# A change to a kernel

A Trainium2 kernel in raw Bass. Each change is traced through the code before it is run; then its result is given, and at the end why.

## The inputs

From the reference program:

~~~python
kernel_name = 'mk_conv_attn_hybrid_d2_conv_nhwc256_r4_9e0107'
~~~

The reference program's inputs, by name, type and shape:

~~~text
x: float32 [8, 56, 56, 64]
L0_conv_W1: float32 [32, 64, 4]
L0_conv_B1: float32 [32, 4]
L0_conv_G1: float32 [32, 4]
L0_conv_Be1: float32 [32, 4]
L0_conv_M1: float32 [32, 4]
L0_conv_V1: float32 [32, 4]
L0_conv_W2: float32 [32, 3, 3, 4, 4]
L0_conv_B2: float32 [32, 4]
L0_conv_G2: float32 [32, 4]
L0_conv_Be2: float32 [32, 4]
L0_conv_M2: float32 [32, 4]
L0_conv_V2: float32 [32, 4]
L0_conv_W3: float32 [32, 4, 64]
L0_conv_B3: float32 [32, 64]
L0_conv_G3: float32 [32, 64]
L0_conv_Be3: float32 [32, 64]
L0_conv_M3: float32 [32, 64]
L0_conv_V3: float32 [32, 64]
L1_attn_ln_gamma: float32 [64]
L1_attn_ln_beta: float32 [64]
L1_attn_f_in_proj_w: float32 [256, 64]
L1_attn_f_conv_w: float32 [128, 1, 4]
L1_attn_f_conv_b: float32 [128]
L1_attn_f_x_proj_w: float32 [48, 128]
L1_attn_f_dt_proj_w: float32 [128, 16]
L1_attn_f_dt_proj_b: float32 [128]
L1_attn_f_A_log: float32 [128, 16]
L1_attn_f_D: float32 [128]
L1_attn_f_out_proj_w: float32 [64, 128]
L1_attn_b_in_proj_w: float32 [256, 64]
L1_attn_b_conv_w: float32 [128, 1, 4]
L1_attn_b_conv_b: float32 [128]
L1_attn_b_x_proj_w: float32 [48, 128]
L1_attn_b_dt_proj_w: float32 [128, 16]
L1_attn_b_dt_proj_b: float32 [128]
L1_attn_b_A_log: float32 [128, 16]
L1_attn_b_D: float32 [128]
L1_attn_b_out_proj_w: float32 [64, 128]
L1_ffn_Wr: float32 [64, 8]
L1_ffn_br: float32 [8]
L1_ffn_ln_g: float32 [8, 64]
L1_ffn_ln_b: float32 [8, 64]
L1_ffn_W1: float32 [8, 64, 256]
L1_ffn_b1: float32 [8, 256]
L1_ffn_W2: float32 [8, 256, 64]
L1_ffn_b2: float32 [8, 64]
~~~

## The kernel

This version passes the check below. Parts that the changes do not touch are left out, as marked.

~~~python
import concourse.bass as bass
from concourse import mybir
from contextlib import ExitStack
F32 = mybir.dt.float32
BF16 = mybir.dt.bfloat16
ALU = mybir.AluOpType
ACT = mybir.ActivationFunctionType
AX = mybir.AxisListType
NB, HH, WW, C = 8, 56, 56, 64
TOK = HH * WW
ROWS = 8
CH = ROWS * WW
NCH = TOK // CH
TT = 112
KT = CH // TT
NT = TOK // TT
PATHS, PD = 32, 4
PW = WW + 2
ZP = PATHS * C // 128
DI, DS, DR, TAPS = 128, 16, 16, 4
EX, HID = 8, 256
MT = EX * HID // 128
# ... lines 23 to 28 stand in the diff
    with ctx:
        def sb(name, shape, dt=F32):
            return ctx.enter_context(nc.sbuf_tensor(name, shape, dt))
        sems = []
        def sem(name):
            s = ctx.enter_context(nc.semaphore(name))
            sems.append(s)
# ... lines 36 to 52 stand in the diff
        bnb = sb("bnb", [128, 18])
        bnbe = sb("bnbe", [128, 18])
        nb3 = sb("nb3", [128, ZP])
        sum_b3 = sb("sum_b3", [128, 1])
# ... lines 57 to 75 left out
        br = sb("br", [TT, EX])
        x_tok = sb("x_tok", [TT, NT, C])
        res = sb("res", [TT, NT, C])
        xn = sb("xn", [128, TOK + 6])
# ... lines 80 to 87 stand in the diff
        tmp = sb("tmp", [TT, 3, KT, C])
        xnt = sb("xnt", [TT, 2, KT, 2, C])
        stat = sb("stat", [TT, 2, 8, KT])
        sq2 = sb("sq2", [TT, NT])
        dtv = sb("dtv", [DI, 2, CH])
        dtu = sb("dtu", [DI, 2, CH])
        sp = sb("sp", [DI, 4, CH])
        bct = sb("bct", [TT, KT, 3, 2 * DS], BF16)
        bcr = sb("bcr", [TT, KT, 2 * DS])
        bc3 = sb("bc3", [96, 2, CH], BF16)
        dA = sb("dA", [DI, 3, CH])
        dBu = sb("dBu", [DI, 2, CH])
# ... lines 100 to 105 stand in the diff
        lg = sp[0:TT, :, :].rearrange("p a b -> p (a b)").rearrange("p (i n e) -> p i n e", n=NT, e=EX)
        l1 = sb("l1", [TT, 8, NT])
        wgt = sb("wgt", [TT, NT, EX])
        wgt3 = sb("wgt3", [TT, NT, 3, EX], BF16)
        wT = sb("wT", [3 * EX, 2, CH], BF16)
        yw = dA
# ... lines 112 to 115 left out
        we1r = zs[0][:, 0:MT * 128].rearrange("p (m h) -> p m h", m=MT)
        outb = dBu[0:TT, :, :].rearrange("p a b -> p (a b)")[:, 0:2 * KT * C].rearrange("p (i k c) -> p i k c", k=KT, c=C)
        ps = [ctx.enter_context(nc.psum_tensor(f"ps{i}", [128, 512], F32)) for i in range(8)]
        x_dram = T["x"].rearrange("b h w c -> b (h w) c").rearrange("b (n p) c -> b p n c", p=TT)
        o_dram = T["out"].rearrange("b h w c -> b (h w) c").rearrange("b (n p) c -> b p n c", p=TT)
        s_load = sem("s_load")
        s_prep = sem("s_prep")
# ... lines 123 to 129 stand in the diff
                 (pick_w_small, "pick_w")]
        for d in range(2):
            LOADS += [(wx[d], f"wx{d}"), (tapw[d], f"tapw{d}"), (wz[d], f"wz{d}"), (wdt_a[d], f"wdt_a{d}"),
                      (wdt_b[d], f"wdt_b{d}"), (wbc[d], f"wbc{d}"), (wo[d], f"wo{d}"), (dvec[d], f"dvec{d}")]
        with nc.Block() as block:
            @block.sync
            def _(sp_):
                for tile, name in LOADS:
# ... lines 138 to 143 stand in the diff
                pool.memset(h1[:, :], 0.0).then_inc(s_pool, 1)
                pool.memset(xn[:, :], 0.0).then_inc(s_pool, 1)
                pool.wait_ge(s_pool, 1)
                pool.wait_ge(s_prep, 1)
                nc.gpsimd.tensor_tensor(bnv[:, :], bnv[:, :], half_pow[:, :], ALU.pow).then_inc(s_pool, 1)
            @block.scalar
            def _(act):
                act.wait_ge(s_load, 16 * len(LOADS))
                for d in range(2):
                    nc.scalar.activation(dvec[d][:, 3:3 + DS], dvec[d][:, 3:3 + DS], ACT.Exp).then_inc(s_act, 1)
            @block.vector
            def _(dve):
                step = [0]
                def then(ins):
                    step[0] += 1
                    ins.then_inc(s_prep, 1)
                    dve.wait_ge(s_prep, step[0])
                V = nc.vector
                dve.wait_ge(s_load, 16 * len(LOADS))
# ... lines 163 to 184 stand in the diff
                dve.wait_ge(s_pe, 1)
                for d in range(2):
                    then(V.tensor_copy(wdt[d][:, :], ps[d][:, 0:DI]))
                then(V.tensor_tensor(be1[:, :], be1[:, :], ps[2][:, 0:MT], ALU.add))
                for e in range(EX):
                    then(V.tensor_scalar(we1[:, 2 * e:2 * e + 2, :], we1[:, 2 * e:2 * e + 2, :],
                                         lng[:, e:e + 1], None, ALU.mult))
                then(V.tensor_copy(we1s[0][:, :, :], we1))
# ... lines 193 to 196 left out
                then(V.tensor_copy(we1s[2][C:128, :, :], we1s[0][C:128, :, :]))
                then(V.tensor_copy(pick_w[:, :, :], pick_w_small[:, :].unsqueeze(2).to_broadcast([3 * EX, EX, C])))
            @block.tensor
            def _(pe):
                pe.wait_ge(s_load, 16 * len(LOADS))
                for d in range(2):
                    nc.tensor.matmul(ps[d][:, 0:DI], wdt_a[d][:, :], wdt_b[d][:, :], start=True, stop=True)
                for m in range(MT):
# ... lines 205 to 220 stand in the diff
        xn_tok, xn_ps, xn_sb = sem("xn_tok"), sem("xn_ps"), sem("xn_sb")
        b_ps, b_sb = sem("b_ps"), sem("b_sb")
        dt_ps, bc_ps, bc_tok, bcT_ps, bcT_sb = (sem(n) for n in ("dt_ps", "bc_ps", "bc_tok", "bcT_ps", "bcT_sb"))
        c_ch, dt_x, dt_e, dt_y, dt_l, dt_ok = (sem(n) for n in ("c_ch", "dt_x", "dt_e", "dt_y", "dt_l", "dt_ok"))
        bb_ps, cb_ps, a_ok, cb_ok = sem("bb_ps"), sem("cb_ps"), sem("a_ok"), sem("cb_ok")
        bu_ok, h_ok, hc_ok, st_ok, y_acc = (sem(n) for n in ("bu_ok", "h_ok", "hc_ok", "st_ok", "y_acc"))
        y_tok, yT_ps, yz_ok, st0 = sem("y_tok"), sem("yT_ps"), sem("yz_ok"), sem("st0")
        o_ps, d_ch, d_tok, dT_ps, dT_sb, lg_ps, lg_ok = (sem(n) for n in
            ("o_ps", "d_ch", "d_tok", "dT_ps", "dT_sb", "lg_ps", "lg_ok"))
        dp_a, dp_r = sem("dp_a"), sem("dp_r")
        e_req, e_ok, w_ok = sem("e_req"), sem("e_ok"), sem("w_ok")
# ... lines 232 to 245 stand in the diff
            link(V.tensor_tensor(tmp[:, 2], xc, xc, ALU.mult))
# ... lines 247 to 257 stand in the diff
                count[0] += 1
                ins.then_inc(s, 1)
                dve.wait_ge(s, count[0])
# ... lines 261 to 263 left out
        def chunk_of(k):
            return k // 2 if k % 2 == 0 else NCH - 1 - k // 2
        with nc.Fori(0, NB) as img:
# ... lines 267 to 273 stand in the diff
                        i = c % 2
                        pool.wait_ge(pw_req, 2 * c + 1)
                        nc.gpsimd.tensor_tensor(stat[:, i, 2, :], stat[:, i, 1, :], half_pow[0:TT, 0:KT], ALU.pow)\
                            .then_inc(pw_done, 1)
                        pool.wait_ge(pw_req, 2 * c + 2)
                        nc.gpsimd.tensor_tensor(stat[:, i, 4, :], stat[:, i, 3, :], half_pow[0:TT, 0:KT], ALU.pow)\
                            .then_inc(pw_done, 1)
                @block.tensor
                def _(pe):
                    def first(c):
# ... lines 284 to 289 stand in the diff
                        last.then_inc(xT_ps, 1)
                        pe.wait_ge(xT_sb, c + 1)
                        if c:
                            pe.wait_ge(h1_sb, c)
# ... lines 294 to 359 stand in the diff
                    A = nc.scalar
                    def evac_x(c):
                        act.wait_ge(xT_ps, c + 1)
                        if c >= 2:
                            act.wait_ge(h1_ps, c - 1)
                        A.activation(xT[:, c % 2, :], ps[0][0:C, 0:CH], ACT.Copy).then_inc(xT_sb, 1)
                        act.wait_ge(h1_ps, c + 1)
                        A.activation(h1v[:, 1 + c * ROWS:1 + (c + 1) * ROWS, 1:1 + WW],
                                     ps[1][:, 0:CH].rearrange("p (r w) -> p r w", w=WW), ACT.Relu,
                                     bias=bnb[:, 0:1], scale=bng[:, 0:1]).then_inc(h1_sb, 1)
# ... lines 370 to 442 stand in the diff
                    for i in range(2 * STEPS):
                        c, d, z = i // 4, (i // 2) % 2, i % 2
                        t0 = c * CH
# ... lines 446 to 448 left out
                        if z:
                            nc.tensor.matmul(bank, wz[d][:, :], xn[0:C, t0 + 3:t0 + 3 + CH], start=True, stop=True)\
                                .then_inc(b_ps, 1)
                        else:
                            at = t0 + 3 * d
# ... lines 454 to 457 left out
                def _(act):
                    for i in range(2 * STEPS):
# ... lines 460 to 464 left out
                        else:
                            nc.scalar.activation(u[d][:, c * CH:(c + 1) * CH], ps[i % 8][:, 0:CH], ACT.Silu,
                                                 bias=dvec[d][:, 0:1]).then_inc(b_sb, 1)
# ... lines 468 to 471 left out
            with nc.Block() as block:
                @block.tensor
                def _(pe):
                    def prep(k):
# ... lines 476 to 482 left out
                        for j in range(KT):
                            last = nc.tensor.matmul(ps[1][0:TT, 32 * j:32 * j + 32],
# ... lines 485 to 487 left out
                    def prep_T(k):
                        pe.wait_ge(bc_tok, k + 1)
                        out = ps[1][0:96, 0:CH // 2].bitcast(BF16)
                        for j in range(KT):
                            last = nc.tensor.transpose(out[:, j * TT:(j + 1) * TT],
                                                       bct[:, j].rearrange("p a b -> p (a b)"), identb[0:TT, 0:TT])
                        last.then_inc(bcT_ps, 1)
                    def fold(g):
                        k, s = g // DS, g % DS
                        pe.wait_ge(hc_ok, g + 1)
                        if s == 0 and k >= 2:
                            pe.wait_ge(y_tok, k - 1)
                        bank = ps[2 if k % 2 == 0 else 7]
                        for j in range(KT):
                            last = nc.tensor.matmul(bank[0:TT, j * 128:(j + 1) * 128],
                                                    hc[:, g % 3, j * TT:(j + 1) * TT], ident[:, :], is_transpose=True,
                                                    start=(s == 0 and j == 0), stop=(s == DS - 1 and j == KT - 1),
                                                    skip_group_check=True)
                        last.then_inc(y_acc, 1)
                    def post(k):
# ... lines 508 to 510 left out
                        for j in range(KT):
                            last = nc.tensor.transpose(ps[0][:, j * TT:(j + 1) * TT], ytok[:, j * 128:(j + 1) * 128],
# ... lines 513 to 659 left out
                def _(pool):
                    P = nc.gpsimd
# ... lines 662 to 671 left out
            with nc.Block() as block:
                @block.tensor
                def _(pe):
                    def outp(c):
                        if c >= 2:
                            pe.wait_ge(d_tok, c - 1)
                        for j in range(KT):
                            t0 = c * CH + j * TT
                            for d in range(2):
                                last = nc.tensor.matmul(ps[c % 2][0:TT, j * C:(j + 1) * C], zs[d][:, t0:t0 + TT],
                                                        wo[d][:, :], start=(d == 0), stop=(d == 1))
                        last.then_inc(o_ps, 1)
                    def route(c):
# ... lines 685 to 688 left out
                        for j in range(KT):
                            last = nc.tensor.transpose(ps[2][:, j * TT:(j + 1) * TT],
# ... lines 691 to 694 left out
                        for j in range(KT):
                            last = nc.tensor.matmul(ps[3][0:TT, (c * KT + j) * EX:(c * KT + j + 1) * EX],
                                                    xn32[:, c % 2, j * TT:(j + 1) * TT], wr[:, :],
                                                    start=True, stop=True)
                        last.then_inc(lg_ps, 1)
# ... lines 700 to 705 left out
                def _(act):
                    for c in range(NCH):
                        act.wait_ge(dT_ps, c + 1)
                        A = nc.scalar
                        cols = slice(c * CH, (c + 1) * CH)
                        A.activation(tok_parts[:, 0, cols], ps[2][:, 0:CH], ACT.Copy).then_inc(dp_a, 1)
# ... lines 712 to 714 left out
                        A.activation(xn32[:, c % 2, :], ps[2][0:C, 0:CH], ACT.Copy).then_inc(dT_sb, 1)
                        act.wait_ge(dp_r, 2 * c + 1)
                        A.activation(tok_parts[C:128, 0, cols], hc[C:128, 0, :], ACT.Copy).then_inc(dp_a, 1)
                        act.wait_ge(dp_r, 2 * c + 2)
                        A.activation(tok_parts[C:128, 1, cols], hc[C:128, 1, :], ACT.Copy).then_inc(dp_a, 1)
# ... lines 720 to 722 left out
                def _(pool):
                    for c in range(NCH):
                        i = c % 2
                        pool.wait_ge(pw_req, 2 * NCH + 2 * c + 1)
                        nc.gpsimd.tensor_tensor(stat[:, i, 2, :], stat[:, i, 1, :], half_pow[0:TT, 0:KT], ALU.pow)\
                            .then_inc(pw_done, 1)
                        pool.wait_ge(pw_req, 2 * NCH + 2 * c + 2)
                        nc.gpsimd.tensor_tensor(stat[:, i, 4, :], stat[:, i, 3, :], half_pow[0:TT, 0:KT], ALU.pow)\
                            .then_inc(pw_done, 1)
                @block.vector
                def _(dve):
                    V = nc.vector
                    link = linker(dve, d_ch)
                    for c in range(NCH):
                        n0 = c * KT
# ... lines 738 to 744 stand in the diff
                        if c >= 2:
                            dve.wait_ge(dT_ps, c - 1)
                            dve.wait_ge(dp_a, 3 * (c - 1))
                        V.tensor_tensor(xnt[:, c % 2, :, 0, :], tmp[:, 1], bc_last(st[:, 4, :], C), ALU.mult)
                        V.tensor_tensor(xnt[:, c % 2, :, 1, :], tmp[:, 1], bc_last(st[:, 4, :], C), ALU.mult)\
# ... lines 750 to 757 left out
                    dve.wait_ge(lg_ps, NCH)
                    L, eq, cand, s1, s2, t8 = (lg[:, i] for i in range(6))
# ... lines 760 to 772 left out
                    V.tensor_tensor(l1[:, 3, :], l1[:, 1, :], l1[:, 0, :], ALU.subtract).then_inc(e_req, 1)
# ... lines 774 to 787 left out
            with nc.Block() as block:
                G = NCH * MT
                @block.tensor
                def _(pe):
                    def up(g):
# ... lines 793 to 795 left out
                        for i in range(3):
                            last = nc.tensor.matmul(ps[g % 3][:, 0:CH], we1s[i][:, m, :],
# ... lines 798 to 800 left out
                    def down(g):
                        P = g // 4
# ... lines 803 to 805 left out
                        for i in range(2):
                            m = ORDER[(g + i) % MT]
                            last = nc.tensor.matmul(ps[3 + P % 2][C * i:C * i + C, 0:CH], we2[:, m, :],
# ... lines 809 to 827 left out
                    def fold(P):
                        p, c = P % PAIRS, P // PAIRS
                        pe.wait_ge(ye_dve, P + 1)
                        if p == 0 and c:
                            pe.wait_ge(o_sum, c)
                        for j in range(KT):
                            last = nc.tensor.matmul(ps[7][0:TT, j * 128:(j + 1) * 128],
                                                    yw[:, P % 3, j * TT:(j + 1) * TT], ident[:, :], is_transpose=True,
                                                    start=(p == 0 and j == 0), stop=(p == PAIRS - 1 and j == KT - 1),
                                                    skip_group_check=True)
                        last.then_inc(ye_T, 1)
# ... lines 839 to 856 left out
                def _(act):
                    def copy_w(c, i):
# ... lines 859 to 863 left out
                        else:
                            P = c * PAIRS + i - 1
# ... lines 866 to 868 left out
                    A = nc.scalar
# ... lines 870 to 881 left out
                def _(dve):
                    V = nc.vector
                    def finish(c):
# ... lines 885 to 891 left out
                        V.tensor_tensor(ob, b7[:, :, C:128], tmp[:, 0], ALU.add).then_inc(o_sum, 1)
                    for P in range(NCH * PAIRS):
# ... lines 894 to 898 left out
                        V.scalar_tensor_tensor(yw[:, P % 3, :], ps[3 + P % 2][:, 0:CH], be2[:, p:p + 1],
                                               wb[:, P % 3, :], ALU.add, ALU.mult).then_inc(ye_dve, 1)
# ... lines 901 to 904 left out
                def _(sp_):
                    for c in range(NCH):
                        sp_.wait_ge(o_sum, c + 1)
                        if c >= 2:
                            sp_.wait_ge(stored[c % 2], 16 * (c // 2))
                        sp_.dma_start(o_dram[img][:, c * KT:(c + 1) * KT, :], outb[:, c % 2])\
                            .then_inc(stored[c % 2], 16)
                    for i in range(2):
                        sp_.wait_ge(stored[i], 16 * ((NCH + 1 - i) // 2))
            for s in loop_sems:
                nc.gpsimd.sem_clear(s)
            nc.all_engine_barrier()
def _layouts(np, I):
    a = {k: np.asarray(v) for k, v in I.items()}
# ... lines 919 to 930 stand in the diff
        return np.concatenate([cv(n + "1").reshape(128, 1), cv(n + "2").reshape(128, 1), third], axis=1)
    rows = lambda n: np.repeat(cv(n + "3"), PD, axis=0)
    L["bnv"] = np.concatenate([wide("V"), rows("V")], axis=1)
    L["bng"] = np.concatenate([wide("G"), rows("G")], axis=1)
    L["bnm"], L["bnb"], L["bnbe"] = wide("M"), wide("B"), wide("Be")
    L["gb"] = np.stack([a["L1_attn_ln_gamma"], a["L1_attn_ln_beta"]], axis=1)
    for d, p in enumerate("fb"):
        m = lambda n: a[f"L1_attn_{p}_{n}"]
        inp = m("in_proj_w").transpose(1, 0)
        L[f"wx{d}"] = np.tile(inp[:, 0:DI].reshape(1, C, 1, DI), (2, 1, 2, 1)).reshape(128, 2, DI)
# ... lines 941 to 953 left out
    L["we1"] = np.tile(f("W1").transpose(1, 0, 2).reshape(C, MT, 128), (2, 1, 1))
    L["pick_w"] = np.tile(np.eye(EX, dtype=np.float32), (3, 1))
# ... lines 956 to 958 left out
    L["lng"], L["lnb"] = (np.tile(f(n).transpose(1, 0), (2, 1)) for n in ("ln_g", "ln_b"))
    L["wr"] = f("Wr")
    L["br"] = np.tile(f("br").reshape(1, EX), (TT, 1))
    return {k: np.ascontiguousarray(v) for k, v in L.items()}
def kernel(**inputs):
# ... lines 964 to 967 left out
    nc = _bacc.Bacc("TRN2", target_bir_lowering=False, num_devices=1)
    arrays, T = {}, {}
    for name, a in _layouts(_np, inputs).items():
# ... lines 971 to 976 stand in the diff
~~~

## The check

Each version is built for the chip and then run in the instruction-level simulator with its race detector on. The run must end, and the outputs must be finite and agree with the reference within bounds. A version can fail by a data race, a semaphore race, a deadlock, NaN or inf, wrong values, a read of memory that it has not written, or a refusal by the build. The simulator fills memory that was never written with NaN and refuses most reads of bytes that still belong to an earlier tile.

## Change 1, to the kernel above

~~~diff
--- before.py
+++ after.py
@@ -23,6 +23,13 @@
 LN_EPS, BN_EPS = 1e-5, 1e-3
 DT_CLAMP = 40.0
 FAR = 1.0e30
+QUADS = 4
+SLAB = (ROWS + 2) * PW
+COMBOS = (0, 1, 2, 0, 1, 0)
+W_COMBOS = (0, 0, 0, 1, 1, 2)
+ZT = 8
+ACT_J = (1, 4, 7, 9, 12, 15)
+DVE_J = tuple(j for j in range(ZP) if j not in ACT_J)
 STEPS = 2 * NCH
 def build(nc, T):
     ctx = ExitStack()
@@ -36,17 +43,19 @@
             return s
         ident = sb("ident", [128, 128])
         identb = sb("identb", [128, 128], BF16)
-        path_mask = sb("path_mask", [128, PATHS])
-        pair_mask = sb("pair_mask", [128, 8])
+        quad_mask = sb("quad_mask", [96, 8])
+        four_mask = sb("four_mask", [96, 4])
         rank8 = sb("rank8", [TT, EX])
         pick_small = sb("pick_small", [96, 2 * DS])
         pick = sb("pick", [96, 2 * DS, 128], BF16)
         half_pow = sb("half_pow", [128, 82])
         w1 = sb("w1", [C, 128])
-        w2c = sb("w2c", [128, 9, PD])
-        w2 = sb("w2", [128, 9, 128])
+        w2c = sb("w2c", [96, 3 * QUADS, PD])
+        w2 = sb("w2", [96, 3 * QUADS, 8 * PD])
         w3c = sb("w3c", [128, C])
-        w3 = sb("w3", [128, 8, C])
+        w3p = sb("w3p", [128, 3, C], BF16)
+        w3x = sb("w3x", [96, ZT, C], BF16)
+        w3 = sb("w3", [96, ZT, 4, C], BF16)
         bnv = sb("bnv", [128, 82])
         bng = sb("bng", [128, 82])
         bnm = sb("bnm", [128, 18])
@@ -80,8 +89,8 @@
         u = [sb(f"u{d}", [DI, TOK]) for d in range(2)]
         zs = [sb(f"zs{d}", [DI, TOK]) for d in range(2)]
         xT = sb("xT", [C, 2, CH])
-        h1 = sb("h1", [128, (HH + 2) * PW])
-        h1v = h1[:, :].rearrange("p (r w) -> p r w", w=PW)
+        h1 = sb("h1", [128, (HH + 2) * PW + 2])
+        h1v = h1[:, 0:(HH + 2) * PW].rearrange("p (r w) -> p r w", w=PW)
         h2 = sb("h2", [128, 2, CH])
         rz = sb("rz", [128, 4, CH])
         acc = sb("acc", [128, 2, CH])
@@ -100,6 +109,9 @@
         hs = sb("hs", [DI, 3, CH])
         cb = sb("cb", [DI, 3, CH])
         hc = sb("hc", [DI, 3, CH])
+        slab = [u[i][0:96, 0:QUADS * SLAB].rearrange("p (q n) -> p q n", q=QUADS) for i in range(2)]
+        h2p = dA[:, :, :].rearrange("p a b -> p (a b)").bitcast(BF16).rearrange("p (i a n) -> p i a n", i=2, a=3)
+        h3 = [zs[i][0:96, :].bitcast(BF16)[:, 0:ZT * CH].rearrange("p (t n) -> p t n", t=ZT) for i in range(2)]
         state = sb("state", [DI, 2, DS])
         ytok = sb("ytok", [TT, KT * 128])
         hg = rz
@@ -123,7 +135,8 @@
         s_pool = sem("s_pool")
         s_pe = sem("s_pe")
         s_act = sem("s_act")
-        LOADS = [(ident, "ident"), (path_mask, "path_mask"), (pair_mask, "pair_mask"), (rank8, "rank8"),
+        s_w3, s_w3d, s_w3x = sem("s_w3"), sem("s_w3d"), sem("s_w3x")
+        LOADS = [(ident, "ident"), (quad_mask, "quad_mask"), (four_mask, "four_mask"), (rank8, "rank8"),
                  (pick_small, "pick"), (w1, "w1"), (w2c, "w2"), (w3c, "w3"), (bnv, "bnv"), (bng, "bng"),
                  (bnm, "bnm"), (bnb, "bnb"), (bnbe, "bnbe"), (gb, "gb"), (we1, "we1"), (we2, "we2"),
                  (be1, "be1"), (be2, "be2"), (lng, "lng"), (lnb, "lnb"), (wr, "wr"), (br, "br"),
@@ -138,6 +151,13 @@
                     src, dst = T[name], tile
                     idx = tuple(slice(None) for _ in tile.shape)
                     sp_.dma_start(dst[idx], src).then_inc(s_load, 16)
+                sp_.wait_ge(s_w3, 1)
+                sp_.dma_start(T["w3_scratch"], w3p[:, :, :]).then_inc(s_w3d, 16)
+                sp_.wait_ge(s_w3d, 16)
+                for k in range(6):
+                    sp_.dma_start(w3x[16 * k:16 * k + 16, :, :],
+                                  T["w3_scratch"][:, W_COMBOS[k], :].rearrange("(t c) n -> c t n", c=16))\
+                       .then_inc(s_w3x, 16)
             @block.gpsimd
             def _(pool):
                 pool.memset(half_pow[:, :], -0.5).then_inc(s_pool, 1)
@@ -163,22 +183,31 @@
                 then(V.tensor_scalar(bnv[:, :], bnv[:, :], BN_EPS, None, ALU.add))
                 then(V.tensor_copy(identb[:, :], ident[:, :]))
                 then(V.tensor_copy(pick[:, :, :], pick_small[:, :].unsqueeze(2).to_broadcast([96, 2 * DS, 128])))
-                for t in range(9):
-                    then(V.tensor_tensor(w2[:, t, :].rearrange("p (a b) -> p a b", b=PD),
-                                         w2c[:, t, :].unsqueeze(1).to_broadcast([128, PATHS, PD]),
-                                         path_mask[:, :].unsqueeze(2).to_broadcast([128, PATHS, PD]), ALU.mult))
+                wide = [96, 3 * QUADS, 8, PD]
+                then(V.tensor_tensor(w2[:, :, :].rearrange("p t (a b) -> p t a b", b=PD),
+                                     w2c[:, :, :].unsqueeze(2).to_broadcast(wide),
+                                     quad_mask[:, :].unsqueeze(1).unsqueeze(3).to_broadcast(wide), ALU.mult))
                 dve.wait_ge(s_pool, 4)
                 then(V.tensor_tensor(bng[:, :], bng[:, :], bnv[:, :], ALU.mult))
                 then(V.tensor_tensor(w3c[:, :], w3c[:, :], bng[:, 18:82], ALU.mult))
-                then(V.tensor_tensor(w3[:, :, :], w3c[:, :].unsqueeze(1).to_broadcast([128, 8, C]),
-                                     pair_mask[:, :].unsqueeze(2).to_broadcast([128, 8, C]), ALU.mult))
+                then(V.tensor_copy(w3p[:, 0, :], w3c[:, :]))
+                then(V.tensor_tensor(w3c[:, :], w3c[:, :], w3p[:, 0, :], ALU.subtract))
+                then(V.tensor_copy(w3p[:, 1, :], w3c[:, :]))
+                then(V.tensor_tensor(w3c[:, :], w3c[:, :], w3p[:, 1, :], ALU.subtract))
+                V.tensor_copy(w3p[:, 2, :], w3c[:, :]).then_inc(s_w3, 1)
                 then(V.tensor_tensor(bnb[:, :], bnb[:, :], bnm[:, :], ALU.subtract))
                 then(V.tensor_tensor(bnb[:, :], bnb[:, :], bng[:, 0:18], ALU.mult))
                 then(V.tensor_tensor(bnb[:, :], bnb[:, :], bnbe[:, :], ALU.add))
                 then(V.tensor_scalar(nb3[:, :], bnb[:, 2:18], -1.0, None, ALU.mult))
-                then(V.reduce_sum(sum_b3[:, :], bnb[:, 2:18].rearrange("p (a b) -> p b a", b=2)[:, 0, :], axis=AX.X))
+                then(V.reduce_sum(sum_b3[:, :], bnb[:, 2:18], axis=AX.X))
+                for j in ACT_J:
+                    then(V.tensor_tensor(sum_b3[:, :], sum_b3[:, :], bnb[:, 2 + j:3 + j], ALU.subtract))
                 for d in range(2):
                     then(V.tensor_tensor(wx[d][:, :, :], wx[d][:, :, :], tapw[d][:, :, :], ALU.mult))
+                dve.wait_ge(s_w3x, 16 * 6)
+                wide = [96, ZT, 4, C]
+                then(V.tensor_tensor(w3[:, :, :, :], w3x[:, :, :].unsqueeze(2).to_broadcast(wide),
+                                     four_mask[:, :].unsqueeze(1).unsqueeze(3).to_broadcast(wide), ALU.mult))
                 dve.wait_ge(s_act, 2)
                 for d in range(2):
                     then(V.tensor_scalar(dvec[d][:, 3:3 + DS], dvec[d][:, 3:3 + DS], -1.0, None, ALU.mult))
@@ -205,16 +234,16 @@
                     last = nc.tensor.matmul(ps[2][:, m:m + 1], we1[0:C, m, :], lnb[0:C, m // 2:m // 2 + 1],
                                             start=True, stop=True)
                 last.then_inc(s_pe, 1)
-        nc.gpsimd.sem_clear(s_load)
-        nc.gpsimd.sem_clear(s_prep)
-        nc.gpsimd.sem_clear(s_pool)
-        nc.gpsimd.sem_clear(s_pe)
-        nc.gpsimd.sem_clear(s_act)
+        for s in sems:
+            nc.gpsimd.sem_clear(s)
         nc.all_engine_barrier()
         x_in = sem("x_in")
         xT_ps, xT_sb = sem("xT_ps"), sem("xT_sb")
         h1_ps, h1_sb = sem("h1_ps"), sem("h1_sb")
-        h2_ps, h2_sb = sem("h2_ps"), sem("h2_sb")
+        h2_ps, h2_p, h2_r = sem("h2_ps"), sem("h2_p"), sem("h2_r")
+        slabbed = [sem("slabbed0"), sem("slabbed1")]
+        bounced = [sem("bounced0"), sem("bounced1")]
+        arranged = [sem("arranged0"), sem("arranged1")]
         z_ps, z_dve, z_act, z_T = sem("z_ps"), sem("z_dve"), sem("z_act"), sem("z_T")
         x1_ps, x1_out = sem("x1_ps"), sem("x1_out")
         a_ch, pw_req, pw_done = sem("a_ch"), sem("pw_req"), sem("pw_done")
@@ -232,14 +261,13 @@
         wb_ps, wb_sb, up_ps, g_ok, dn, ye_dve, ye_T, o_sum, out_ok = (sem(n) for n in
             ("wb_ps", "wb_sb", "up_ps", "g_ok", "dn", "ye_dve", "ye_T", "o_sum", "out_ok"))
         stored = [sem("stored0"), sem("stored1")]
-        loop_sems = sems[5:]
+        loop_sems = sems[8:]
         def tile4(bank, n):
             return bank[0:TT, 0:KT * n].rearrange("p (k n) -> p k n", n=n)
         def bc_last(ap, n):
             return ap.unsqueeze(2).to_broadcast([ap.shape[0], ap.shape[1], n])
-        def norm_steps(dve, link, src, xc, i, pw_n):
-            V = nc.vector
-            st = stat[:, i]
+        def norm_sums(link, src, xc, i):
+            V, st = nc.vector, stat[:, i]
             link(V.reduce_sum(st[:, 0, :], src, axis=AX.X))
             link(V.tensor_scalar(st[:, 0, :], st[:, 0, :], 1.0 / C, None, ALU.mult))
             link(V.tensor_tensor(xc, src, bc_last(st[:, 0, :], C), ALU.subtract))
@@ -247,11 +275,12 @@
             link(V.reduce_sum(st[:, 5, :], tmp[:, 2], axis=AX.X))
             link(V.tensor_scalar(st[:, 5, :], st[:, 5, :], 1.0 / C, None, ALU.mult))
             V.tensor_scalar(st[:, 1, :], st[:, 5, :], LN_EPS, None, ALU.add).then_inc(pw_req, 1)
+        def norm_again(dve, link, i, pw_n):
+            V, st = nc.vector, stat[:, i]
             dve.wait_ge(pw_done, pw_n + 1)
             link(V.tensor_tensor(st[:, 3, :], st[:, 5, :], st[:, 2, :], ALU.mult))
             link(V.tensor_tensor(st[:, 3, :], st[:, 3, :], st[:, 2, :], ALU.mult))
             V.tensor_scalar(st[:, 3, :], st[:, 3, :], LN_EPS, None, ALU.add).then_inc(pw_req, 1)
-            dve.wait_ge(pw_done, pw_n + 2)
         def linker(dve, s):
             count = [0]
             def link(ins):
@@ -267,7 +296,44 @@
             with nc.Block() as block:
                 @block.sync
                 def _(sp_):
+                    def shift(c):
+                        sp_.wait_ge(h1_sb, min(c + 2, NCH))
+                        if c >= 2:
+                            sp_.wait_ge(h2_ps, c - 1)
+                        for dx in range(3):
+                            at = c * ROWS * PW + dx
+                            for q in range(QUADS):
+                                sp_.dma_start(slab[c % 2][32 * dx:32 * dx + 32, q, :],
+                                              h1[32 * q:32 * q + 32, at:at + SLAB]).then_inc(slabbed[c % 2], 16)
+                    def put(c):
+                        if c >= 2:
+                            sp_.wait_ge(arranged[c % 2], 48 * (c // 2))
+                        for a in range(3):
+                            sp_.wait_ge(h2_p, 3 * c + a + 1)
+                            sp_.dma_start(T["h2_scratch"][c % 2, a].rearrange("c t n -> t c n"), h2p[:, c % 2, a, :])\
+                               .then_inc(bounced[c % 2], 16)
+                    def arrange(c):
+                        sp_.wait_ge(bounced[c % 2], 48 * (c // 2 + 1))
+                        if c >= 2:
+                            sp_.wait_ge(z_ps, ZP * (c - 1))
+                        src = T["h2_scratch"][c % 2].rearrange("a c t n -> (a c) t n")
+                        row = 0
+                        for parts in (3, 2, 1):
+                            sp_.dma_start(h3[c % 2][row:row + 16 * parts, :, :], src[0:16 * parts])\
+                               .then_inc(arranged[c % 2], 16)
+                            row += 16 * parts
                     sp_.dma_start(x_tok[:, :, :], x_dram[img]).then_inc(x_in, 16)
+                    shift(0)
+                    shift(1)
+                    put(0)
+                    arrange(0)
+                    for c in range(NCH):
+                        if c + 1 < NCH:
+                            put(c + 1)
+                        if c + 2 < NCH:
+                            shift(c + 2)
+                        if c + 1 < NCH:
+                            arrange(c + 1)
                 @block.gpsimd
                 def _(pool):
                     for c in range(NCH):
@@ -284,6 +350,8 @@
                         pe.wait_ge(x_in, 16)
                         if c:
                             pe.wait_ge(xT_sb, c)
+                        if c >= 4:
+                            pe.wait_ge(xn_sb, c - 3)
                         for k in range(KT):
                             last = nc.tensor.transpose(ps[0][0:C, k * TT:(k + 1) * TT], x_tok[:, c * KT + k, :],
                                                        ident[0:TT, 0:TT])
@@ -294,66 +362,71 @@
                         nc.tensor.matmul(ps[1][:, 0:CH], w1[:, :], xT[:, c % 2, :], start=True, stop=True)\
                             .then_inc(h1_ps, 1)
                     def second(c):
-                        pe.wait_ge(h1_sb, min(c + 2, NCH))
+                        pe.wait_ge(slabbed[c % 2], 16 * 3 * QUADS * (c // 2 + 1))
                         if c:
-                            pe.wait_ge(h2_sb, c)
-                        for t in range(9):
-                            dy, dx = t // 3, t % 3
-                            last = nc.tensor.matmul(ps[2][:, 0:CH], w2[:, t, :],
-                                                    h1v[:, c * ROWS + dy:c * ROWS + dy + ROWS, dx:dx + WW],
-                                                    start=(t == 0), stop=(t == 8))
+                            pe.wait_ge(h2_p, 3 * c - 2)
+                        for dy in range(3):
+                            for q in range(QUADS):
+                                rows = slab[c % 2][:, q, dy * PW:(dy + ROWS) * PW]
+                                last = nc.tensor.matmul(ps[2][32 * q:32 * q + 32, 0:CH], w2[:, dy * QUADS + q, :],
+                                                        rows.rearrange("p (r w) -> p r w", w=PW)[:, :, 0:WW],
+                                                        start=(dy == 0), stop=(dy == 2))
                         last.then_inc(h2_ps, 1)
+                    def fold(c, m):
+                        n = len(ACT_J)
+                        if m < n:
+                            src = rz[:, (c * n + m) % 4, :]
+                            pe.wait_ge(z_act, c * n + m + 1)
+                        else:
+                            src = acc[:, c % 2, :]
+                            pe.wait_ge(z_dve, (c + 1) * len(DVE_J))
+                        if m == 0 and c:
+                            pe.wait_ge(x1_out, c)
+                        for k in range(KT):
+                            last = nc.tensor.matmul(ps[3][0:TT, k * 128:(k + 1) * 128], src[:, k * TT:(k + 1) * TT],
+                                                    ident[:, :], is_transpose=True, start=(m == 0 and k == 0),
+                                                    stop=(m == n and k == KT - 1), skip_group_check=True)
+                        last.then_inc(z_T, 1)
                     def third(c):
-                        def fold(m):
-                            src = rz[:, m % 4, :] if m < ZP // 2 else acc[:, c % 2, :]
-                            if m < ZP // 2:
-                                pe.wait_ge(z_act, c * ZP // 2 + m + 1)
-                            else:
-                                pe.wait_ge(z_dve, c * ZP // 2 + ZP // 2)
-                            if m == 0 and c:
-                                pe.wait_ge(x1_out, c)
-                            for k in range(KT):
-                                last = nc.tensor.matmul(ps[3][0:TT, k * 128:(k + 1) * 128],
-                                                        src[:, k * TT:(k + 1) * TT], ident[:, :], is_transpose=True,
-                                                        start=(m == 0 and k == 0), stop=(m == ZP // 2 and k == KT - 1),
-                                                        skip_group_check=True)
-                            last.then_inc(z_T, 1)
-                        pe.wait_ge(h2_sb, c + 1)
+                        pe.wait_ge(arranged[c % 2], 48 * (c // 2 + 1))
+                        m = 0
                         for j in range(ZP):
-                            g = c * ZP + j
-                            if g >= 4:
-                                pe.wait_ge(z_dve if j % 2 == 0 else z_act, (g - 4) // 2 + 1)
-                            q, jj = j // 4, j % 4
-                            nc.tensor.matmul(ps[4 + j % 4][:, 0:CH], w3[32 * q:32 * q + 32, 2 * jj:2 * jj + 2, :],
-                                             h2[32 * q:32 * q + 32, c % 2, :], start=True, stop=True,
-                                             tile_position=(32 * q, 0)).then_inc(z_ps, 1)
-                            if j % 2 == 1 and j >= 5:
-                                fold((j - 5) // 2)
-                        for m in range((ZP - 4) // 2, ZP // 2 + 1):
-                            fold(m)
+                            g = c * ZP + j - 4
+                            if g >= 0:
+                                cc, jj = g // ZP, g % ZP
+                                if jj in ACT_J:
+                                    pe.wait_ge(z_act, cc * len(ACT_J) + ACT_J.index(jj) + 1)
+                                else:
+                                    pe.wait_ge(z_dve, cc * len(DVE_J) + DVE_J.index(jj) + 1)
+                            nc.tensor.matmul(ps[4 + j % 4][:, 0:CH],
+                                             w3[:, j // 2, 2 * (j % 2):2 * (j % 2) + 2, :].rearrange("p a b -> p (a b)"),
+                                             h3[c % 2][:, j // 2, :], start=True, stop=True).then_inc(z_ps, 1)
+                            if m < len(ACT_J) and j >= ACT_J[m] + 4:
+                                fold(c, m)
+                                m += 1
+                        return m
                     def norm_T(c):
                         pe.wait_ge(xn_tok, c + 1)
-                        pe.wait_ge(xT_sb, min(c + 3, NCH))
+                        pe.wait_ge(xT_sb, min(c + 5, NCH))
                         if c:
                             pe.wait_ge(xn_sb, c)
                         for k in range(KT):
-                            last = nc.tensor.transpose(ps[0][64:64 + C, k * TT:(k + 1) * TT] if False else
-                                                       ps[2][0:C, k * TT:(k + 1) * TT], xnt[:, c % 2, k, 0, :],
+                            last = nc.tensor.transpose(ps[0][0:C, k * TT:(k + 1) * TT], xnt[:, c % 2, k, 0, :],
                                                        ident[0:TT, 0:TT])
                         last.then_inc(xn_ps, 1)
-                    first(0)
-                    first(1)
+                    for c in range(3):
+                        first(c)
                     second(0)
                     for c in range(NCH):
-                        if c + 2 < NCH:
-                            first(c + 2)
                         if c + 1 < NCH:
                             second(c + 1)
-                        third(c)
-                        if c >= 1:
-                            pe.wait_ge(h2_sb, min(c + 2, NCH))
+                        m = third(c)
+                        if c + 3 < NCH:
+                            first(c + 3)
+                        for i in range(m, len(ACT_J) + 1):
+                            fold(c, i)
+                        if c:
                             norm_T(c - 1)
-                            pe.wait_ge(xn_sb, c)
                     norm_T(NCH - 1)
                 @block.scalar
                 def _(act):
@@ -370,73 +443,124 @@
                     def evac_h2(c):
                         act.wait_ge(h2_ps, c + 1)
                         if c >= 2:
-                            act.wait_ge(z_ps, ZP * (c - 1))
+                            act.wait_ge(bounced[c % 2], 48 * (c // 2))
                         A.activation(h2[:, c % 2, :], ps[2][:, 0:CH], ACT.Relu,
-                                     bias=bnb[:, 1:2], scale=bng[:, 1:2]).then_inc(h2_sb, 1)
+                                     bias=bnb[:, 1:2], scale=bng[:, 1:2])
+                        A.activation(h2p[:, c % 2, 0, :], ps[2][:, 0:CH], ACT.Relu,
+                                     bias=bnb[:, 1:2], scale=bng[:, 1:2]).then_inc(h2_p, 1)
+                    def part(c, i):
+                        act.wait_ge(h2_r, 2 * c + i)
+                        A.activation(h2p[:, c % 2, i, :], sp[:, i, :], ACT.Copy).then_inc(h2_p, 1)
                     def evac_xn(c):
                         act.wait_ge(xn_ps, c + 1)
                         t0 = c * CH
-                        A.activation(xn[0:C, 3 + t0:3 + t0 + CH], ps[2][0:C, 0:CH], ACT.Identity,
+                        A.activation(xn[0:C, 3 + t0:3 + t0 + CH], ps[0][0:C, 0:CH], ACT.Identity,
                                      bias=gb[:, 1:2], scale=gb[:, 0:1])
-                        A.activation(xn[C:128, 2 + t0:2 + t0 + CH], ps[2][0:C, 0:CH], ACT.Identity,
+                        A.activation(xn[C:128, 2 + t0:2 + t0 + CH], ps[0][0:C, 0:CH], ACT.Identity,
                                      bias=gb[:, 1:2], scale=gb[:, 0:1]).then_inc(xn_sb, 1)
-                    evac_x(0)
-                    evac_x(1)
+                    def rectify(c, m):
+                        n, j = len(ACT_J), ACT_J[m]
+                        act.wait_ge(z_ps, c * ZP + j + 1)
+                        gg = c * n + m - 4
+                        if gg >= 0:
+                            act.wait_ge(z_T, (gg // n) * (n + 1) + gg % n + 1)
+                        A.activation(rz[:, (c * n + m) % 4, :], ps[4 + j % 4][:, 0:CH], ACT.Relu,
+                                     bias=bnb[:, 2 + j:3 + j]).then_inc(z_act, 1)
+                    for c in range(3):
+                        evac_x(c)
                     evac_h2(0)
+                    part(0, 1)
+                    part(0, 2)
                     for c in range(NCH):
-                        if c + 2 < NCH:
-                            evac_x(c + 2)
-                        if c + 1 < NCH:
+                        more = c + 1 < NCH
+                        if more:
                             evac_h2(c + 1)
-                        for m in range(ZP // 2):
-                            g = c * (ZP // 2) + m
-                            act.wait_ge(z_ps, c * ZP + 2 * m + 2)
-                            if g >= 4:
-                                gg = g - 4
-                                act.wait_ge(z_T, (gg // 8) * 9 + gg % 8 + 1)
-                            A.activation(rz[:, m % 4, :], ps[4 + (2 * m + 1) % 4][:, 0:CH], ACT.Relu,
-                                         bias=bnb[:, 3 + 2 * m:4 + 2 * m]).then_inc(z_act, 1)
-                        if c >= 1:
+                        rectify(c, 0)
+                        rectify(c, 1)
+                        if more:
+                            part(c + 1, 1)
+                        rectify(c, 2)
+                        rectify(c, 3)
+                        if more:
+                            part(c + 1, 2)
+                        rectify(c, 4)
+                        rectify(c, 5)
+                        if c + 3 < NCH:
+                            evac_x(c + 3)
+                        if c:
                             evac_xn(c - 1)
                     evac_xn(NCH - 1)
                 @block.vector
                 def _(dve):
                     V = nc.vector
                     link = linker(dve, a_ch)
-                    def sums(c):
-                        a = acc[:, c % 2, :]
-                        if c >= 2:
-                            dve.wait_ge(z_T, 9 * (c - 1))
-                        for m in range(ZP // 2):
-                            z = ps[4 + (2 * m) % 4][:, 0:CH]
-                            dve.wait_ge(z_ps, c * ZP + 2 * m + 1)
-                            if m:
-                                dve.wait_ge(z_dve, c * (ZP // 2) + m)
-                                V.scalar_tensor_tensor(a, z, nb3[:, 2 * m:2 * m + 1], a, ALU.max, ALU.add)\
-                                    .then_inc(z_dve, 1)
-                            else:
-                                V.tensor_scalar(a, z, nb3[:, 0:1], sum_b3[:, 0:1], ALU.max, ALU.add)\
-                                    .then_inc(z_dve, 1)
-                    def norms(c):
+                    def rectify(c, m):
+                        j, a = DVE_J[m], acc[:, c % 2, :]
+                        z = ps[4 + j % 4][:, 0:CH]
+                        if m == 0 and c >= 2:
+                            dve.wait_ge(z_T, (len(ACT_J) + 1) * (c - 1))
+                        dve.wait_ge(z_ps, c * ZP + j + 1)
+                        if m:
+                            dve.wait_ge(z_dve, c * len(DVE_J) + m)
+                            V.scalar_tensor_tensor(a, z, nb3[:, j:j + 1], a, ALU.max, ALU.add).then_inc(z_dve, 1)
+                        else:
+                            V.tensor_scalar(a, z, nb3[:, j:j + 1], sum_b3[:, 0:1], ALU.max, ALU.add)\
+                                .then_inc(z_dve, 1)
+                    def remainder(c, i):
+                        dve.wait_ge(h2_p, 3 * c + i)
+                        if i == 1 and c:
+                            dve.wait_ge(h2_p, 3 * c)
+                        src = h2[:, c % 2, :] if i == 1 else sp[:, 1, :]
+                        V.tensor_tensor(sp[:, i, :], src, h2p[:, c % 2, i - 1, :], ALU.subtract).then_inc(h2_r, 1)
+                    def paths_out(c):
                         n0 = c * KT
-                        r = res[:, n0:n0 + KT, :]
                         b3 = tile4(ps[3], 128)
-                        dve.wait_ge(z_T, 9 * (c + 1))
+                        dve.wait_ge(z_T, (len(ACT_J) + 1) * (c + 1))
                         link(V.tensor_tensor(tmp[:, 0], b3[:, :, 0:C], x_tok[:, n0:n0 + KT, :], ALU.add))
-                        ins = V.tensor_tensor(tmp[:, 1], b3[:, :, C:128], tmp[:, 0], ALU.add)
-                        ins.then_inc(x1_out, 1)
+                        V.tensor_tensor(tmp[:, 1], b3[:, :, C:128], tmp[:, 0], ALU.add).then_inc(x1_out, 1)
                         dve.wait_ge(x1_out, c + 1)
-                        link(V.tensor_scalar(r, tmp[:, 1], 0.0, None, ALU.max))
-                        norm_steps(dve, link, r, tmp[:, 0], c % 2, 2 * c)
-                        link(V.tensor_tensor(tmp[:, 1], tmp[:, 0], bc_last(stat[:, c % 2, 2, :], C), ALU.mult))
-                        link(V.tensor_tensor(r, r, tmp[:, 1], ALU.add))
+                        link(V.tensor_scalar(res[:, n0:n0 + KT, :], tmp[:, 1], 0.0, None, ALU.max))
+                    def tokens_out(c):
+                        r, st = res[:, c * KT:(c + 1) * KT, :], stat[:, c % 2]
+                        link(V.tensor_tensor(tmp[:, 1], tmp[:, 0], bc_last(st[:, 2, :], C), ALU.mult))
+                        V.tensor_tensor(r, r, tmp[:, 1], ALU.add)
+                        dve.wait_ge(pw_done, 2 * c + 2)
                         if c >= 2:
                             dve.wait_ge(xn_ps, c - 1)
-                        V.tensor_tensor(xnt[:, c % 2, :, 0, :], tmp[:, 1], bc_last(stat[:, c % 2, 4, :], C), ALU.mult)\
+                        V.tensor_tensor(xnt[:, c % 2, :, 0, :], tmp[:, 1], bc_last(st[:, 4, :], C), ALU.mult)\
                             .then_inc(xn_tok, 1)
-                    for c in range(NCH):
-                        sums(c)
-                        norms(c)
+                    remainder(0, 1)
+                    remainder(0, 2)
+                    for c in range(NCH + 1):
+                        here, more, behind = c < NCH, c + 1 < NCH, c > 0
+                        if here:
+                            rectify(c, 0)
+                            rectify(c, 1)
+                        if behind:
+                            paths_out(c - 1)
+                        if here:
+                            rectify(c, 2)
+                            rectify(c, 3)
+                        if more:
+                            remainder(c + 1, 1)
+                        if here:
+                            rectify(c, 4)
+                        if behind:
+                            norm_sums(link, res[:, (c - 1) * KT:c * KT, :], tmp[:, 0], (c - 1) % 2)
+                        if here:
+                            rectify(c, 5)
+                            rectify(c, 6)
+                        if more:
+                            remainder(c + 1, 2)
+                        if behind:
+                            norm_again(dve, link, (c - 1) % 2, 2 * (c - 1))
+                        if here:
+                            rectify(c, 7)
+                            rectify(c, 8)
+                        if behind:
+                            tokens_out(c - 1)
+                        if here:
+                            rectify(c, 9)
             with nc.Block() as block:
                 @block.tensor
                 def _(pe):
@@ -738,7 +862,9 @@
                         r = res[:, n0:n0 + KT, :]
                         dve.wait_ge(o_ps, c + 1)
                         link(V.tensor_tensor(r, tile4(ps[c % 2], C), r, ALU.add))
-                        norm_steps(dve, link, r, tmp[:, 0], c % 2, 2 * NCH + 2 * c)
+                        norm_sums(link, r, tmp[:, 0], c % 2)
+                        norm_again(dve, link, c % 2, 2 * NCH + 2 * c)
+                        dve.wait_ge(pw_done, 2 * NCH + 2 * c + 2)
                         st = stat[:, c % 2]
                         link(V.tensor_tensor(sq2[:, n0:n0 + KT], st[:, 3, :], st[:, 4, :], ALU.mult))
                         link(V.tensor_tensor(tmp[:, 1], tmp[:, 0], bc_last(st[:, 2, :], C), ALU.mult))
@@ -919,12 +1045,13 @@
     L = {"x": a["x"]}
     cv = lambda n: a["L0_conv_" + n]
     L["ident"] = np.eye(128, dtype=np.float32)
-    L["path_mask"] = np.repeat(np.eye(PATHS, dtype=np.float32), PD, axis=0)
-    L["pair_mask"] = np.tile(np.repeat(np.eye(8, dtype=np.float32), PD, axis=0), (4, 1))
+    own = np.repeat(np.eye(8, dtype=np.float32), PD, axis=0)
+    L["quad_mask"] = np.tile(own, (3, 1))
+    L["four_mask"] = np.tile(own[0:16, 0:4], (6, 1))
     L["rank8"] = np.tile(np.arange(EX, 0, -1, dtype=np.float32), (TT, 1))
     L["pick"] = np.tile(np.eye(2 * DS, dtype=np.float32), (3, 1))
     L["w1"] = cv("W1").transpose(1, 0, 2).reshape(C, 128)
-    L["w2"] = cv("W2").transpose(0, 3, 1, 2, 4).reshape(128, 9, PD)
+    L["w2"] = cv("W2").reshape(QUADS, 8, 3, 3, PD, PD).transpose(3, 1, 4, 2, 0, 5).reshape(96, 3 * QUADS, PD)
     L["w3"] = cv("W3").reshape(128, C)
     def wide(n):
         third = cv(n + "3").reshape(ZP, 2, C).transpose(1, 2, 0).reshape(128, ZP)
@@ -971,6 +1098,8 @@
         arrays[f"in_{name}_dram"] = a
         T[name] = nc.dram_tensor(f"in_{name}_dram", a.shape, _mybir.dt.from_np(a.dtype), kind="ExternalInput").ap()
     T["out"] = nc.dram_tensor("out_0_dram", (NB, HH, WW, C), _mybir.dt.float32, kind="ExternalOutput").ap()
+    T["h2_scratch"] = nc.dram_tensor("h2_scratch", (2, 3, 16, ZT, CH), BF16, kind="Internal").ap()
+    T["w3_scratch"] = nc.dram_tensor("w3_scratch", (128, 3, C), BF16, kind="Internal").ap()
     build(nc, T)
     r = _run(nc, [arrays], core_ids=[0])
     return r.results[0]["out_0_dram"]
~~~

### Trace

Step 1. The diff in order.
- Constants: QUADS=4, SLAB=(8+2)*58=580, ZT=8, ACT_J has 6 entries, DVE_J the other 10.
- Tiles: the masks become `quad_mask` and `four_mask`; `w2c`, `w2` and `w3` change shape; `w3p` and `w3x` are new; `h1` gains 2 columns.
- Views: `slab` over `u`, `h2p` over `dA`, `h3` over `zs`.
- Prep: semaphores `s_w3`, `s_w3d`, `s_w3x`; a DRAM bounce of the split w3; new w2, w3 and `sum_b3` arithmetic; all prep semaphores cleared in a loop.
- Loop semaphores: `h2_sb` gives way to `h2_p`, `h2_r`, `slabbed`, `bounced`, `arranged`; `loop_sems = sems[8:]`. `norm_steps` splits in two.
- Block 1: the sync queue gains `shift`/`put`/`arrange`; PE, ACT and DVE are rescheduled; `norm_T` moves from ps[2] to ps[0].
- Last attention block: the split norm calls. Layouts: masks and w2. Two Internal DRAM scratches.

Step 2. Sizes. 4*580=2320 fits TOK=3136 in `u`. `dA` is 3*448 fp32, so 2688 bf16 = 2*3*448. `h3` takes 3584 of 6272 bf16. The last shift reads to 6*464+2+580=3366, exactly 58*58+2, and `pool.memset(h1[:, :], 0.0)` covers the two extra columns. SBUF changes by 7288 added against 6960 removed bytes, +328 per partition; the total cannot be formed from the printed lines.

Step 3. Prep weights. Does `w3` get its bytes in time? `w3p[:, 2]` increments `s_w3`, SP waits 1, writes the scratch, waits `s_w3d` 16, issues six loads, and the DVE waits `s_w3x` 96 before reading. Bands of 16 rows carry W parts 0,0,0,1,1,2, while `arrange` writes rows 0-47, 48-79, 80-95 with h parts 0,1,2,0,1,0. These pair as the six products intend. `four_mask` picks path r//4, and pair j is t=j//2, columns 2*(j%2): paths 2j and 2j+1. Eight semaphores precede `x_in`, so `sems[8:]` skips the prep ones.

Step 4. `sum_b3`: the sum over 16 columns minus the six ACT_J columns leaves the ten DVE biases, as max(z,-b)+b needs.

Step 5. `second`. Four groups of three matmuls sit in quadrants 0..3 of ps[2], each opened with start at dy=0. The Trainium skill's PSUM page makes the cleared region the bank times the quadrants written, so a start in quadrant 1 leaves quadrant 0's bits. Column tiles may share a bank. No tile position is passed for the start at partition 96; the skill puts the column tile at the output's start partition, and 96 is among the allowed ones. How the builder infers it is not printed.

Step 6. h2 split hand-offs, c=0: evac_h2 makes h2_p=1; remainder(0,1) waits 1 and makes h2_r=1; part(0,1) waits 1 and makes h2_p=2; remainder(0,2) waits 2; part(0,2) makes 3. `put(0)` waits 1, 2, 3. For c=2, evac_h2 waits bounced[0]≥48, the whole of put(0). `arrange(2)` waits z_ps 16, which is third(0) done. The put pairs an [8,16,448] DRAM view with [128,448]; element counts agree, and the builder's shape rule is not printed.

Step 7. Does iteration c=0 run? first(0..2) bring h1_sb to 3; shift(1) needs min(3,7)=3, so both slabs load. second(0) and second(1) issue; second(1) needs h2_p≥1. third(0) waits arranged[0]≥48, which put(0) and arrange(0) give. j=4 waits z_dve for jj=0; j=5 waits z_act for jj=1; then fold(0,0) waits z_act 1. ACT's part(1,1) follows rectify(0,1), whose j=4 needs only DVE's first result. DVE's remainder(1,1) comes after rectify(0,3), j=5, also reachable. Then first(3) waits `xT_sb` 3, already met. The remaining folds bring z_T to 7. No norm_T is issued, since `if c:` is false.

Step 8. Iteration c=1. second(2) needs slabbed[0]=384 from shift(2), whose h1_sb≥4 comes from evac_x(3), fed by first(3). third(1) waits arranged[1]≥48; put(1) and arrange(1) supply it. fold(1,0) waits x1_out 1, and paths_out(0) comes after rectify(1,1) with z_T at 7. All this proceeds.

Step 9. Next on PE in c=1 is `if c + 3 < NCH: first(c + 3)`, so first(4). Its new lines are `if c >= 4: pe.wait_ge(xn_sb, c - 3)`, a wait for xn_sb≥1. Who raises xn_sb to 1? Only `evac_xn(0)`, which begins with `act.wait_ge(xn_ps, 1)`. xn_ps is incremented only at the end of `norm_T`. Where is norm_T(0) issued? In the same iteration c=1, `if c: norm_T(c - 1)`, after first(4) and the remaining folds. No earlier norm_T exists. PE therefore holds first(4) for an increment that needs an instruction behind it in its own stream.

Step 10. Could the loop reset or an earlier image leave xn_sb at 1? On the first image it has had no increment. `loop_sems` includes it and is cleared after each image, so later images start at zero as well. Could the sequencer pass the wait? The skill allows the PE to pull weight loads ahead, while matmuls keep program order; norm_T's transposes cannot overtake. norm_T(0) moreover waits `xT_sb` min(0+5,7)=5, which is evac_x(4), and that needs first(4). The two waits close a ring on ps[0]: first(4) after norm_T(0), norm_T(0) after first(4).

Step 11. Do the other engines break it? ACT in c=1 reaches evac_x(4) and waits xT_ps 5, before evac_xn(0). DVE can finish tokens_out(0) and raise xn_tok, yet it raises neither xn_sb nor xT_sb. SP's shift(3) waits h1_sb 5, also behind first(4). All are left waiting.

Step 12. Remaining places, briefly. Each third wait on a bank names its last reader, and acc reuse at c≥2 waits 7*(c-1) folds. The norm split in the later block keeps its wait before st[:, 4] is read.

Step 13. Weighing. The ring in steps 9 and 10 is met on every schedule, in the first image at chunk 1, once the build accepts the kernel. The builder questions (the put shapes, the tile at partition 96) are possible only, and no printed line settles them. No data race was found ahead of the ring. The forecast is a hang.

Verdict before the run: it deadlocks (chance of passing: 3 in 100).

### Result

The version deadlocked.

~~~text
DeadlockException: Deadlock detected!
simulate(): machine quiescent with 26 timeline(s) still parked — deadlock:
  core 0 I-1260: parked on SemWait { wait: SyncWait { sync_type: semaphore, id: 109, ant_name: Some("xT_ps"), wait_mode: sem_ge_imm, wait_value: Some(5), wait_reg: None }, receive_overhead_ns: 4 }
  core 0 I-1524: parked on SemWait { wait: SyncWait { sync_type: semaphore, id: 122, ant_name: Some("z_ps"), wait_mode: sem_ge_imm, wait_value: Some(33), wait_reg: None }, receive_overhead_ns: 7 }
  core 0 I-358: parked on SemWait { wait: SyncWait { sync_type: semaphore, id: 112, ant_name: Some("h1_sb"), wait_mode: sem_ge_imm, wait_value: Some(5), wait_reg: None }, receive_overhead_ns: 0 }
  core 0 I-473: parked on SemWait { wait: SyncWait { sync_type: semaphore, id: 129, ant_name: Some("pw_req"), wait_mode: sem_ge_imm, wait_value: Some(3), wait_reg: None }, receive_overhead_ns: 35 }
[cut]
~~~

## Trying a fix

Steps 9 to 11 found this: I-1260's xT_ps 5 is evac_x(4), I-358's h1_sb 5 is shift(3), and both need first(4). With norm_T(c - 5) the latest transpose into ps[0] before first(c), its wait must start at chunk 5 and count c - 4.

~~~diff
--- before.py
+++ after.py
@@ -351,6 +351,6 @@
                         if c:
                             pe.wait_ge(xT_sb, c)
-                        if c >= 4:
-                            pe.wait_ge(xn_sb, c - 3)
+                        if c >= 5:
+                            pe.wait_ge(xn_sb, c - 4)
                         for k in range(KT):
                             last = nc.tensor.transpose(ps[0][0:C, k * TT:(k + 1) * TT], x_tok[:, c * KT + k, :],
~~~

The PE order on ps[0] becomes first(4), norm_T(0), first(5), norm_T(1), first(6), norm_T(2). Then first(5) waits xn_sb 1 and first(6) waits xn_sb 2, each raised by an ACT instruction ahead of the matching evac_x. The waits on xT_sb inside norm_T already match this order, so no read of ps[0] loses its guard. Storage does not change. Wrong values or a race in the new split and DRAM bounce could still be hidden; the recounted waits show none. Chance of passing: 88 in 100.

The patched version passed the check.

The run confirms the patch on the simulator; the patched version was not run on a chip. It cures the fault: the `xn_sb` wait starts one chunk later with a count one lower, and it still guards ps[0]. It gives up no overlap and no part of the change. The forecast's "The PE order on ps[0] becomes" is inexact: that issue order was already in the code, and only the wait's count and first chunk changed.

## Why change 1 failed

The deciding rule comes from the code: a wait cannot be met by an increment that depends on a later instruction of its own stream. Before the change the two jobs had separate banks: `first` wrote ps[0] and had no wait for `xn_sb`, while `norm_T` wrote ps[2], so its wait for `xT_sb` closed no ring. A chip would hang too; not run.

The trace in hindsight. The forecast was right. Step 9 decided it, and step 10 added the return arc. Step 11's positions for ACT and SP are the ones the message shows, and `z_ps` 33 agrees with the DVE having got past `tokens_out(0)`.

The open doubts of steps 5 and 6, the tile at partition 96 and the put's [8,16,448] shape, are settled for the build and simulator: the failing version ran, and the patched version passed with those lines in place. No second fault was named, and none showed.

To carry over. When a wait is added to an engine's stream, for instance to protect a bank that two pipelined jobs now share, list the instructions in the engine's own issue order and confirm, at every trip where the wait is active, that the increment waited for depends on nothing issued after the wait.
